# A change to a kernel

A Trainium2 kernel in raw Bass. Each change is traced through the code before it is run; then its result is given, and at the end why.

## The inputs

From the reference program:

~~~python
kernel_name = 'mk_lm_tower_d1_tok_ids2048_r4_dfc9c4'
~~~

The reference program's inputs, by name, type and shape:

~~~text
x: int32 [4, 1024]
L0_tok_W: float32 [32000, 512]
L0_tok_delta_values: float32 [32768]
L0_tok_token_indices: int32 [64]
L0_attn_Wq: float32 [512, 512]
L0_attn_Wk: float32 [512, 128]
L0_attn_Wv: float32 [512, 128]
L0_attn_Wo: float32 [512, 512]
L0_ffn_w1: float32 [2048, 512]
L0_ffn_b1: float32 [2048]
L0_ffn_ln_g: float32 [2048]
L0_ffn_ln_b: float32 [2048]
L0_ffn_w2: float32 [512, 2048]
L0_ffn_b2: float32 [512]
~~~

## The kernel

This version passes the check below. Parts that the changes do not touch are left out, as marked.

~~~python
from contextlib import ExitStack
import concourse.bass as bass
from concourse import mybir
F32 = mybir.dt.float32
BF16 = mybir.dt.bfloat16
I32 = mybir.dt.int32
U32 = mybir.dt.uint32
ALU = mybir.AluOpType
ACT = mybir.ActivationFunctionType
AX = mybir.AxisListType.X
P = 128
BATCH, SEQ = 4, 1024
TOKENS = BATCH * SEQ
VOCAB, D = 32000, 512
N_TRAIN = 64
HEADS, KV_HEADS, HD = 32, 8, 16
REP = HEADS // KV_HEADS
INNER = 2048
EPS = 1e-5
ROUND = 1.5 * 2.0 ** 23
DC = D // P
TB = SEQ // P
NT = TOKENS // P
IC = INNER // P
HC = HEADS * HD // P
BANK = 512
QH = SEQ // BANK
UC = INNER // BANK
Q_PARTS = (0, 0, 0, 1, 1, 2)
K_PARTS = (0, 1, 2, 0, 1, 0)
PART_ROWS = len(Q_PARTS) * HD
MAX_ROWS = 2
# ... lines 33 to 38 stand in the diff
S1_BLOCKS = REP * TB * QH
S1_LEAD = 6
def plan_stage1(share):
    last = (KV_HEADS - 1) * GROUP_ITEMS - S1_LEAD
    rate = S1_BLOCKS * (KV_HEADS - 1) / (sum(share(x) for x in range(last)) or 1)
    done, total = [], 0.0
    for x in range(last):
        total += rate * share(x)
        done.append(total)
    ahead = max(S1_BLOCKS * g - done[g * GROUP_ITEMS - S1_LEAD - 1] for g in range(1, KV_HEADS))
    order, at, used = [], {}, 0
    pending = []
    for x in range(-1, last + 3):
        until = S1_BLOCKS * KV_HEADS if x >= last else int(S1_BLOCKS + ahead + (done[x] if x >= 0 else 0) + 0.999)
        events = [("max", g, S1_BLOCKS) for due, g in pending if due <= x]
        pending = [(due, g) for due, g in pending if due > x]
        for block in range(used, min(until, S1_BLOCKS * KV_HEADS)):
            g, i = divmod(block, S1_BLOCKS)
            events.append(("block", g, i))
            if i == S1_BLOCKS - 1 and g == 0:
                events.append(("max", 0, S1_BLOCKS))
            elif i == S1_BLOCKS - 1:
                pending.append((x + 2, g))
            used = block + 1
        for event in events:
            blocks = used_blocks(order) + (event[0] == "block")
            at.setdefault(x, []).append((len(order),) + event)
            order.append(event + (blocks,))
    return order, at
def used_blocks(order):
    return order[-1][3] if order else 0
class Names:
    pass
def semaphores(nc, stack):
    def sem(name):
        return stack.enter_context(nc.semaphore(name))
# ... lines 75 to 85 left out
    batch = Names()
    batch.gather = gather
    batch.x_row = sem("x_row_loaded")
    batch.idx = sem("indices_copied")
    batch.hot = sem("one_hot_ready")
    batch.delta = sem("delta_in_psum")
    batch.h0 = sem("h0_ready")
    batch.h0_stored = sem("h0_stored")
    batch.p_vec = sem("project_vector_chain")
    batch.p_var = sem("variance_ready")
    batch.p_rstd = sem("rstd_ready")
    batch.p_norm = sem("normalised_ready")
    batch.x_tr = sem("x_transposes_in_psum")
    batch.x_t = sem("x_t_ready")
    batch.v_ps = sem("v_in_psum")
    batch.v_sb = sem("v_ready")
    batch.v_const = sem("v_ones_set")
    batch.qk_ps = sem("qk_in_psum")
    batch.qk_hi = sem("qk_high_ready")
    batch.qk_r1 = sem("qk_remainder_ready")
    batch.qk_mid = sem("qk_middle_ready")
    batch.qk_lo = sem("qk_low_ready")
    batch.part_st = [sem(f"qk_parts_stored{i}") for i in range(2)]
    batch.qk_load = [sem(f"qk_parts_loaded{i}") for i in range(QK_SLOTS)]
    batch.ones = sem("score_ones_set")
    batch.s1 = sem("stage1_in_psum")
    batch.s1_read = sem("stage1_read")
    batch.a_vec = sem("attend_vector_chain")
    batch.negmax = sem("negmax_ready")
    batch.mrow = sem("max_rows_ready")
    batch.mrow_st = sem("max_rows_stored")
    batch.mrow_ld = sem("max_rows_loaded")
    batch.s2 = sem("stage2_in_psum")
    batch.exp = sem("exp_ready")
    batch.pv = sem("pv_done")
    batch.o = sem("outputs_ready")
    batch.sum_st = sem("sums_stored")
    batch.sum_ld = sem("sums_loaded")
    batch.rec = sem("reciprocals_ready")
    batch.rec_st = sem("reciprocals_stored")
    batch.rec_ld = sem("reciprocals_loaded")
    batch.on = sem("outputs_normalised")
    batch.at = sem("attn_t_landed")
    batch.f_h = [sem(f"h0_loaded{t}") for t in range(TB)]
    batch.wo = sem("wo_in_psum")
    batch.h1 = sem("h1_ready")
    batch.h1_b2 = sem("h1_plus_b2_ready")
    batch.f_vec = sem("ffn_vector_chain")
    batch.f_pool = sem("ffn_pool_chain")
    batch.g_stats = sem("g_stats_ready")
    batch.y_max = sem("y_absmax_ready")
    batch.f_var = sem("h1_variance_ready")
    batch.f_r0 = sem("h1_rstd_ready")
    batch.x2 = sem("x2_ready")
    batch.x2_ss = sem("x2_squares_ready")
    batch.x2_r = sem("x2_rms_ready")
    batch.xq = sem("xq_ready")
    batch.xq_tr = sem("xq_transposes_in_psum")
    batch.xq_t = sem("xq_t_ready")
    batch.u_ps = sem("u_in_psum")
    batch.u = sem("u_ready")
    batch.tanh = sem("tanh_ready")
    batch.silu = sem("silu_ready")
    batch.gelu = sem("gelu_ready")
    batch.g_var = sem("g_variance_ready")
    batch.y = sem("y_ready")
    batch.y_ss = sem("y_squares_ready")
    batch.y_r = sem("y_rms_ready")
    batch.y_qs = sem("y_scale_ready")
    batch.y_shift = sem("y_shifted_ready")
    batch.yq = sem("yq_ready")
    batch.yq_tr = sem("yq_transposes_in_psum")
    batch.yq_t = sem("yq_t_ready")
    batch.o_ps = sem("ffn_out_in_psum")
    batch.f_o = sem("ffn_out_ready")
    batch.out_st = [sem(f"out_stored{i}") for i in range(4)]
    last = sem("batch_last")
# ... lines 163 to 165 left out
def set_up(nc, S, M, A):
    with ExitStack() as ctx:
        def sb(name, shape, dt=F32):
            return ctx.enter_context(nc.sbuf_tensor(name, shape, dt))
# ... lines 170 to 183 left out
        block = ctx.enter_context(nc.Block())
        @block.sync
        def _(sp):
            sp.dma_start(rows_of_stage(stage, DC), rows_of(A.w1t)).then_inc(S.ffn_w[0], 16)
            sp.dma_start(xc_i[:], A.x_col).then_inc(S.small, 16)
            for half in range(2):
                rows = slice(half * N_TRAIN, (half + 1) * N_TRAIN)
                sp.dma_start(t_i[rows, :], A.tokens).then_inc(S.small, 16)
                sp.dma_start(dl[rows, :], A.delta_t).then_inc(S.small, 16)
            for dst, src in ((M.wq, A.wq), (M.wk, A.wk), (M.wv, A.wv), (M.wo, A.wo)):
                sp.dma_start(dst[:], rows_of(src)).then_inc(S.proj_w, 16)
            for dst, src in ((M.b1, A.b1), (M.ln_g, A.ln_g), (M.ln_b, A.ln_b), (M.b2, A.b2)):
                sp.dma_start(dst[:], src.partition_broadcast(P)).then_inc(S.proj_w, 16)
# ... lines 197 to 200 left out
        def _(pool):
            pool.memset(M.ident[:], 0.0).then_inc(S.const, 1)
            pool.memset(M.neg_half[:], -0.5).then_inc(S.const, 1)
# ... lines 204 to 207 left out
            for w in range(2):
                pool.wait_ge(S.abs_sum, w + 1)
                pool.partition_all_reduce(abs_tot[:, w:w + 1], abs_sum[:, w:w + 1], P,
                                          bass.bass_isa.ReduceOp.add).then_inc(S.abs_tot, 1)
        @block.vector
        def _(dve):
            n = [0]
            def link(ins):
                n[0] += 1
                ins.then_inc(S.vec, 1)
                dve.wait_ge(S.vec, n[0])
# ... lines 219 to 238 left out
            for w, dst in enumerate((M.w1q, M.w2q)):
# ... lines 240 to 242 left out
                dve.tensor_reduce(abs_sum[:, w:w + 1], abs_part[:], AX, ALU.add).then_inc(S.abs_sum, 1)
# ... lines 244 to 247 left out
                link(dve.tensor_scalar(M.w_dq[:, w:w + 1], M.w_mean[:, w:w + 1], 1.0 / 127.0, None, ALU.mult))
                link(dve.tensor_scalar(stage[:], stage[:], w_scale[:, w:w + 1], 1.0, ALU.mult, ALU.min))
                link(dve.tensor_scalar(stage[:], stage[:], -1.0, ROUND, ALU.max, ALU.add))
                last = dve.tensor_scalar(dst[:].rearrange("p c n -> p (c n)"), stage[:], ROUND, None,
                                         ALU.subtract)
# ... lines 253 to 259 stand in the diff
        def ps(name, shape, dt=F32):
            return ctx.enter_context(nc.psum_tensor(name + tag, shape, dt))
        x_i = sb("x_i", [P, SEQ], I32)
        x_f = sb("x_f", [P, SEQ])
        x_n = sb("x_n", [P, SEQ])
        hot = sb("hot", [P, SEQ], BF16)
# ... lines 266 to 268 left out
        veps = sb("p_veps", [P, TB])
        rstd = sb("p_rstd_sb", [P, TB])
        xn = sb("xn", [P, 2, D])
# ... lines 272 to 298 stand in the diff
            pool.wait_ge(S.idx, 1)
            for t in range(TB):
                pool.indirect_dma_start(out=h[:, t, :], out_offset=None, in_=A.W,
                                        in_offset=bass.IndirectOffsetOnAxis(ap=M.idx_b[:, t:t + 1], axis=0),
                                        ).then_inc(S.gather[t], 16)
# ... lines 304 to 318 stand in the diff
            def link(ins):
                n[0] += 1
                ins.then_inc(S.p_vec, 1)
                dve.wait_ge(S.p_vec, n[0])
            dve.wait_ge(S.x_row, 16)
            link(dve.tensor_copy(x_f[:], x_i[:]))
            link(dve.tensor_scalar(x_n[:], x_f[:], 0.0, float(VOCAB), ALU.is_lt, ALU.mult))
            link(dve.tensor_tensor(x_f[:], x_f[:], x_n[:], ALU.add))
            link(dve.tensor_scalar(x_f[:], x_f[:], 0.0, float(VOCAB - 1), ALU.max, ALU.min))
            dve.tensor_scalar(hot[:], x_f[:], M.tok[:], None, ALU.is_equal).then_inc(S.hot, 1)
# ... lines 329 to 335 stand in the diff
                dve.tensor_scalar(veps[:, t:t + 1], mv[:, t, 1:2], EPS, None, ALU.add).then_inc(S.p_var, 1)
            def normalise(t):
                dve.wait_ge(S.p_rstd, t + 1)
                if t >= 2:
                    dve.wait_ge(S.x_tr, t - 1)
                dve.tensor_scalar(xn[:, t % 2, :], h[:, t, :], mv[:, t, 0:1], rstd[:, t:t + 1],
                                  ALU.subtract, ALU.mult).then_inc(S.p_norm, 1)
            def remainder(i):
                scale = HD ** -0.5 if qk_items[i][1] < HC else 1.0
                dve.wait_ge(S.qk_hi, i + 1)
                if i >= 2:
                    dve.wait_ge(S.qk_lo, i - 1)
                dve.scalar_tensor_tensor(out=r1[:, i % 2, :], in0=ps_q[:, i % 2, :], scalar=scale,
                                         in1=parts[:, i % 2, 0, :], op0=ALU.mult,
                                         op1=ALU.subtract).then_inc(S.qk_r1, 1)
            for t in range(TB + 1):
                if t < TB:
# ... lines 353 to 360 stand in the diff
                act.wait_ge(S.x_tr, t + 1)
                act.activation(x_t[:, :, t * P:(t + 1) * P],
                               ps_t[:, t % 2, :].rearrange("p (c t) -> p c t", c=DC), ACT.Copy).then_inc(S.x_t, 1)
            def copy_v(t):
                act.wait_ge(S.v_ps, t + 1)
                if t == 0:
                    act.wait_ge(S.v_const, 2)
                act.activation(M.v[:, t, :, 1:1 + HD],
                               ps_v[:, 0:KV_HEADS * HD].rearrange("p (g d) -> p g d", g=KV_HEADS),
                               ACT.Copy).then_inc(S.v_sb, 1)
            def split(i):
                scale = HD ** -0.5 if qk_items[i][1] < HC else 1.0
                act.wait_ge(S.qk_ps, i + 1)
                if i >= 2:
                    act.wait_ge(S.part_st[i % 2], i // 2 * 16)
# ... lines 376 to 393 stand in the diff
                if t >= 2:
                    pe.wait_ge(S.x_t, t - 1)
                for c in range(DC):
                    last = pe.transpose(ps_t[:, t % 2, c * P:(c + 1) * P], xn[:, t % 2, c * P:(c + 1) * P],
                                        M.ident[:])
                last.then_inc(S.x_tr, 1)
            def values(t):
                pe.wait_ge(S.x_t, t + 1)
                if t >= 1:
                    pe.wait_ge(S.v_sb, t)
                for c in range(DC):
                    last = pe.matmul(ps_v[:, 0:KV_HEADS * HD], x_t[:, c, t * P:(t + 1) * P], M.wv[:, c, :],
                                     start=(c == 0), stop=(c == DC - 1))
                last.then_inc(S.v_ps, 1)
            def queries_keys(i):
                half, m = qk_items[i]
                w = M.wq[:, :, m * P:(m + 1) * P] if m < HC else M.wk[:]
                if i >= 2:
                    pe.wait_ge(S.qk_r1, i - 1)
                for c in range(DC):
                    last = pe.matmul(ps_q[:, i % 2, :], w[:, c, :], x_t[:, c, half * BANK:(half + 1) * BANK],
                                     start=(c == 0), stop=(c == DC - 1))
# ... lines 416 to 543 stand in the diff
                    ffn.rms_x2(t)
                for t in beside(AT_NORM + 2, x):
                    ffn.add_b2(t)
                for t in beside(AT_SILU, x):
                    ffn.silu(t)
                for t in beside(AT_STATS_G + UC, x):
# ... lines 550 to 556 stand in the diff
            def link(ins):
# ... lines 558 to 600 stand in the diff
                    ffn.stats_h1(t)
# ... lines 602 to 620 left out
                for t in beside(AT_QUANT_Y, x):
# ... lines 622 to 636 stand in the diff
                    act.wait_ge(S.pv, tile - 1)
                act.wait_ge(S.s2, x + 1)
                act.activation(probs[:, tile % 2, 2 * pair:2 * pair + 2, :], ps_s2[:, x % 2, :, :],
# ... lines 640 to 642 left out
            for x in range(ITEMS):
# ... lines 644 to 656 left out
                for half in range(2):
                    for t in beside(AT_YT + 2 * half + 1, x):
                        ffn.copy_yq_t(t, half)
                if x >= SEG_ITEMS and x % SEG_ITEMS == 1:
                    outputs(x // SEG_ITEMS - 1)
# ... lines 662 to 689 stand in the diff
                    pe.wait_ge(S.mrow_ld, 16 * (g + 1))
                if x >= 2:
# ... lines 692 to 699 stand in the diff
                g, kt = tile // TB // QH, tile % TB
                pe.wait_ge(S.exp, 2 * (tile + 1))
                if kt == 0 and tile >= TB:
                    pe.wait_ge(S.o, tile // TB)
                for j in range(REP):
                    last = pe.matmul(ps_o[j * VW:(j + 1) * VW, :], M.v[:, kt, g, :], probs[:, tile % 2, j, :],
                                     start=(kt == 0), stop=(kt == TB - 1), skip_group_check=True)
# ... lines 707 to 719 stand in the diff
                if x % 2 == 1 and x > 1:
                    weigh(x // 2 - 1)
            weigh(ITEMS // 2 - 1)
FFN_PERIOD = 26
# ... lines 724 to 746 left out
def ffn_share(x):
# ... lines 748 to 753 left out
def ffn_uses_at(x):
    pieces = []
    for t in range(TB):
        at = x - FFN_PERIOD * t
# ... lines 758 to 769 left out
    bank, before, last, count = {}, {}, {}, {}
    for use in order:
# ... lines 772 to 774 left out
        bank[use], before[use], last[k] = k, last.get(k), use
    return bank, before
def read_of(S, use):
    kind, t, n = use
# ... lines 779 to 783 left out
    F.bank, F.before = plan
    F.h1 = sb("h1", [P, slots["h1"], D])
    F.at = sb("at", [P, slots["at"], HC, P])
# ... lines 787 to 799 left out
    F.veps, F.r0, F.ss, F.mx = (sb("c_" + n, [P, TB]) for n in ("veps", "r0", "ss", "mx"))
# ... lines 801 to 809 left out
    steps = Names()
# ... lines 811 to 825 left out
    steps.load, steps.store, steps.wait_stores = load, store, wait_stores
    return steps
def ffn_gpsimd(pool, S, M, F):
    steps = Names()
    n = [0]
    def link(ins):
        n[0] += 1
        ins.then_inc(S.f_pool, 1)
        pool.wait_ge(S.f_pool, n[0])
# ... lines 835 to 861 left out
    steps.rstd_h1, steps.rms_x2, steps.add_b2, steps.silu = rstd_h1, rms_x2, add_b2, silu
    steps.scale_g, steps.rms_y = scale_g, rms_y
    return steps
def ffn_vector(dve, S, M, F, link):
    steps = Names()
# ... lines 867 to 935 left out
    steps.residual, steps.stats_h1, steps.norm_x2, steps.max_x2 = residual, stats_h1, norm_x2, max_x2
    steps.scale_x2, steps.quantise_x2, steps.dequantise_u = scale_x2, quantise_x2, dequantise_u
    steps.stats_g, steps.variance_g, steps.max_y = stats_g, variance_g, max_y
    steps.scale_y, steps.quantise_y, steps.finish = scale_y, quantise_y, finish
    return steps
def ffn_scalar(act, S, M, F):
    steps = Names()
# ... lines 943 to 972 left out
    def copy_yq_t(t, half):
# ... lines 974 to 976 left out
        act.activation(F.yq_t[:, t % ys, half * 2 * BANK:(half + 1) * 2 * BANK],
                       F.banks[:, F.bank["yt", t, half], :].bitcast(BF16), ACT.Copy).then_inc(S.yq_t, 1)
    steps.square_x2, steps.copy_xq_t, steps.tanh, steps.gelu = square_x2, copy_xq_t, tanh, gelu
    steps.square_y, steps.round_y, steps.copy_yq_t = square_y, round_y, copy_yq_t
    return steps
def ffn_tensor(pe, S, M, F):
    steps = Names()
    ats, qs, ys = (F.slots[k] for k in ("at", "xq", "yq"))
    def bank(use):
        if F.before[use] is not None:
            pe.wait_ge(*read_of(S, F.before[use]))
        return F.banks[:, F.bank[use], :]
    def project_out(t, c):
# ... lines 990 to 992 left out
        last = pe.matmul(F.banks[:, F.bank["wo", t, 0], :], F.at[:, t % ats, c, :], M.wo[:, c, :],
                         start=(c == 0), stop=(c == HC - 1))
        if c == HC - 1:
            last.then_inc(S.wo, 1)
    def transpose_xq(t):
# ... lines 998 to 1001 left out
        last.then_inc(S.xq_tr, 1)
    def product_1(t, n):
        out = bank(("u", t, n))
        pe.wait_ge(S.xq_t, t + 1)
        for c in range(DC):
            last = pe.matmul(out, F.xq_t[:, t % qs, c * P:(c + 1) * P], M.w1q[:, c, n * BANK:(n + 1) * BANK],
                             start=(c == 0), stop=(c == DC - 1))
        last.then_inc(S.u_ps, 1)
    def transpose_yq(t, half):
        out = bank(("yt", t, half)).bitcast(BF16)
        pe.wait_ge(S.yq, t + 1)
        for c in range(IC // 2):
            ic = half * IC // 2 + c
            last = pe.transpose(out[:, c * P:(c + 1) * P], F.yq[:, t % ys, ic * P:(ic + 1) * P], M.ident_bf[:])
        last.then_inc(S.yq_tr, 1)
    def product_2(t, half):
        if half == 0:
            bank(("f2", t, 0))
        pe.wait_ge(S.yq_t, 2 * t + half + 1)
        for c in range(half * IC // 2, (half + 1) * IC // 2):
            last = pe.matmul(F.banks[:, F.bank["f2", t, 0], :], F.yq_t[:, t % ys, c * P:(c + 1) * P],
                             M.w2q[:, c, :], start=(c == 0), stop=(c == IC - 1), skip_group_check=True)
        if half == 1:
            last.then_inc(S.o_ps, 1)
    def run(kind, t, n, piece):
        if kind == "wo":
            project_out(t, piece)
        elif kind == "xt":
            transpose_xq(t)
        elif kind == "u":
            product_1(t, n)
        elif kind == "yt":
            transpose_yq(t, n)
        else:
            product_2(t, piece)
    steps.run = run
    return steps
def feed_forward(nc, S, M, A, b, tag):
    with ExitStack() as ctx:
        def sb(name, shape, dt=F32):
            return ctx.enter_context(nc.sbuf_tensor(name + tag, shape, dt))
        def steps(*stages):
            return [(stage, s - lag) for s in range(TB + max(lag for _, lag in stages))
                    for stage, lag in stages if 0 <= s - lag < TB]
        banks = ctx.enter_context(nc.psum_tensor("ffn_banks" + tag, [P, 8, BANK], F32))
        kinds = steps(("wo", 0), ("xt", 2), ("u", 2), ("yt", 5), ("f2", 5))
        order = [(kind, t, n) for kind, t in kinds for n in range({"u": UC, "yt": 2}.get(kind, 1))]
        F = ffn_memory(sb, banks, plan_banks(order, {"wo": (0,), "xt": (1,), "u": (2, 3, 4), "yt": (5, 6),
                                                     "f2": (7,)}), slots=FFN_SLOTS_ALONE)
# ... lines 1051 to 1062 stand in the diff
                stage(t)
        @block.vector
        def _(dve):
            n = [0]
            def link(ins):
# ... lines 1068 to 1073 stand in the diff
                    for stage in per_chunk:
                        for c in range(UC):
                            stage(t, c)
                return run
# ... lines 1078 to 1084 left out
        def _(act):
# ... lines 1086 to 1093 left out
        def _(pe):
# ... lines 1095 to 1098 left out
def lm_tower(nc, x_row, x_col, W, delta_t, tokens, wq, wk, wv, wo, w1t, b1, ln_g, ln_b, w2t, b2, out):
    with ExitStack() as ctx:
        setup, batch, batch_range = semaphores(nc, ctx)
        def sb(name, shape, dt=F32):
            return ctx.enter_context(nc.sbuf_tensor(name, shape, dt))
        def dram(name, shape, dt=F32):
            return nc.dram_tensor(name, shape, dt, kind="Internal").ap()
        A = Names()
        A.x_row = x_row
        A.x_col = x_col
        A.W = W
        A.delta_t = delta_t
        A.tokens = tokens
        A.wq = wq
        A.wk = wk
        A.wv = wv
        A.wo = wo
        A.w1t = w1t
        A.b1 = b1
        A.ln_g = ln_g
        A.ln_b = ln_b
        A.w2t = w2t
        A.b2 = b2
        A.out = out
        A.attn_dram = dram("attn_dram", [HEADS * HD, TOKENS])
        A.h_dram = dram("h_dram", [TOKENS, D])
        A.q_dram = dram("q_dram", [3, HC, P, SEQ], BF16)
        A.k_dram = dram("k_dram", [3, P, SEQ], BF16)
        A.max_dram = dram("max_dram", [MAX_ROWS, REP * SEQ], BF16)
        A.sum_dram = dram("sum_dram", [REP * SEQ])
        A.rec_dram = dram("rec_dram", [REP * SEQ])
        M = Names()
        M.ident = sb("ident", [P, P])
        M.ident_bf = sb("ident_bf", [P, P], BF16)
        M.neg_half = sb("neg_half", [P, 1])
        M.round_c = sb("round_c", [P, 1])
        M.idx_all = sb("idx_all", [P, NT], U32)
        M.idx_b = sb("idx_b", [P, TB], U32)
        M.tok = sb("tok", [P, 1])
# ... lines 1138 to 1147 left out
        M.w1q = sb("w1q", [P, DC, INNER], BF16)
        M.w2q = sb("w2q", [P, IC, D], BF16)
# ... lines 1150 to 1163 stand in the diff
    import concourse.bacc as _bacc
    from concourse import mybir as _mybir
# ... lines 1166 to 1189 left out
~~~

## The check

Each version is built for the chip and then run in the instruction-level simulator with its race detector on. The run must end, and the outputs must be finite and agree with the reference within bounds. A version can fail by a data race, a semaphore race, a deadlock, NaN or inf, wrong values, a read of memory that it has not written, or a refusal by the build. The simulator fills memory that was never written with NaN and refuses most reads of bytes that still belong to an earlier tile.

## Change 1, to the kernel above

~~~diff
--- before.py
+++ after.py
@@ -33,6 +33,7 @@
 SCORE_ROWS = PART_ROWS + MAX_ROWS
 VW = 32
 QK_SLOTS = 3
+QK_LOADS = len(Q_PARTS) * 2 * 16
 SEG_ITEMS = TB * REP // 2
 GROUP_ITEMS = QH * SEG_ITEMS
 ITEMS = KV_HEADS * GROUP_ITEMS
@@ -253,7 +254,119 @@
                 last.then_inc(S.w1_read, 1)
 def rows_of_stage(stage, chunks):
     return stage[:].rearrange("p (c n) -> p c n", c=chunks)
-def project(nc, S, M, A, b, tag):
+def attention_memory(nc, ctx, S1, tag):
+    T = Names()
+    T.q6 = [ctx.enter_context(nc.sbuf_tensor(f"q6_{i}" + tag, [SCORE_ROWS, REP, SEQ], BF16)) for i in range(QK_SLOTS)]
+    T.k6 = [ctx.enter_context(nc.sbuf_tensor(f"k6_{i}" + tag, [SCORE_ROWS, SEQ], BF16)) for i in range(QK_SLOTS)]
+    T.half_max = ctx.enter_context(nc.sbuf_tensor("half_max" + tag, [P, 2, S1_BLOCKS], F32))
+    T.neg_max = ctx.enter_context(nc.sbuf_tensor("neg_max" + tag, [P, REP * TB], F32))
+    T.neg_max_bf = ctx.enter_context(nc.sbuf_tensor("neg_max_bf" + tag, [P, MAX_ROWS * REP * TB], BF16))
+    T.max_rows = ctx.enter_context(nc.sbuf_tensor("max_rows" + tag, [MAX_ROWS * REP * TB, P], BF16))
+    T.ps_s1 = ctx.enter_context(nc.psum_tensor("ps_s1" + tag, [P, 2, BANK], F32))
+    T.order, T.at = S1
+    return T
+def stage1_sync(sp, S, A, T):
+    steps = Names()
+    def load_qk(g):
+        slot = g % QK_SLOTS
+        if g >= QK_SLOTS:
+            sp.wait_ge(S.s2, GROUP_ITEMS * (g - QK_SLOTS + 1))
+        m, r0 = g // 2, (g % 2) * REP * HD
+        for i in range(len(Q_PARTS)):
+            rows = slice(i * HD, (i + 1) * HD)
+            src = A.q_dram[Q_PARTS[i], m, r0:r0 + REP * HD, :].rearrange("(j d) t -> d j t", j=REP)
+            sp.dma_start(T.q6[slot][rows], src).then_inc(S.qk_load[slot], 16)
+            sp.dma_start(T.k6[slot][rows], A.k_dram[K_PARTS[i], g * HD:(g + 1) * HD, :],
+                         ).then_inc(S.qk_load[slot], 16)
+    def place_max(g):
+        sp.wait_ge(S.mrow, g + 1)
+        sp.dma_start(A.max_dram.rearrange("r (a t) -> (r a) t", t=P), T.max_rows[:]).then_inc(S.mrow_st, 16)
+        sp.wait_ge(S.mrow_st, 16 * (g + 1))
+        sp.dma_start(T.q6[g % QK_SLOTS][PART_ROWS:SCORE_ROWS].rearrange("r j t -> r (j t)"),
+                     A.max_dram).then_inc(S.mrow_ld, 16)
+    steps.load_qk, steps.place_max = load_qk, place_max
+    return steps
+def stage1_vector(dve, S, T, link):
+    def stage1_max(use, g, i):
+        dve.wait_ge(S.s1, use + 1)
+        dve.tensor_reduce(T.half_max[:, g % 2, i:i + 1], T.ps_s1[:, use % 2, :], AX, ALU.max).then_inc(S.s1_read, 1)
+    def negate(g):
+        dve.wait_ge(S.s1_read, (g + 1) * S1_BLOCKS)
+        link(dve.tensor_reduce(T.neg_max[:], T.half_max[:, g % 2, :].rearrange("p (a h) -> p a h", h=QH), AX,
+                               ALU.max, negate=True))
+        link(dve.tensor_copy(T.neg_max_bf[:, 0:REP * TB], T.neg_max[:]))
+        dve.tensor_tensor(T.neg_max_bf[:, REP * TB:], T.neg_max[:], T.neg_max_bf[:, 0:REP * TB],
+                          ALU.subtract).then_inc(S.negmax, 1)
+    def copy_max_rows(use, g):
+        dve.wait_ge(S.s1, use + 1)
+        if g >= 1:
+            dve.wait_ge(S.mrow_st, 16 * g)
+        dve.tensor_copy(T.max_rows[:], T.ps_s1[:, use % 2, :].bitcast(BF16)[0:MAX_ROWS * REP * TB, 0:P],
+                        ).then_inc(S.mrow, 1)
+    def run(use, kind, g, i):
+        if kind == "max":
+            copy_max_rows(use, g)
+            return
+        stage1_max(use, g, i)
+        if i == S1_BLOCKS - 1:
+            negate(g)
+    return run
+def stage1_tensor(pe, S, M, T):
+    def run(use, kind, g, i):
+        if use >= 2:
+            last_kind, last_g, _, blocks = T.order[use - 2]
+            if last_kind == "max":
+                pe.wait_ge(S.mrow, last_g + 1)
+            else:
+                pe.wait_ge(S.s1_read, blocks)
+        bank, slot = T.ps_s1[:, use % 2, :], g % QK_SLOTS
+        if kind == "max":
+            pe.wait_ge(S.negmax, g + 1)
+            pe.transpose(bank.bitcast(BF16)[0:MAX_ROWS * REP * TB, 0:P], T.neg_max_bf[:],
+                         M.ident_bf[:]).then_inc(S.s1, 1)
+            return
+        if i == 0:
+            pe.wait_ge(S.qk_load[slot], QK_LOADS * (g // QK_SLOTS + 1))
+        j, t, half = i // (TB * QH), i // QH % TB, i % QH
+        pe.matmul(bank, T.q6[slot][0:PART_ROWS, j, t * P:(t + 1) * P],
+                  T.k6[slot][0:PART_ROWS, half * BANK:(half + 1) * BANK], start=True, stop=True).then_inc(S.s1, 1)
+    return run
+def output_sync(sp, S, A, M, first_token, earlier):
+    steps = Names()
+    def spread_sums(g):
+        n = g + earlier
+        sp.dma_start(A.sum_dram.rearrange("(j t) -> j t", j=REP), M.o[0:P:VW, g % 2, :]).then_inc(S.sum_st, 16)
+        sp.wait_ge(S.sum_st, 16 * (n + 1))
+        sp.dma_start(M.sums[:], A.sum_dram.rearrange("(p n) -> p n", p=P)).then_inc(S.sum_ld, 16)
+    def place_reciprocals(g):
+        n = g + earlier
+        sp.wait_ge(S.rec, n + 1)
+        sp.dma_start(A.rec_dram.rearrange("(p n) -> p n", p=P), M.rec[:]).then_inc(S.rec_st, 16)
+        sp.wait_ge(S.rec_st, 16 * (n + 1))
+        if n >= 1:
+            sp.wait_ge(S.on, n)
+        for j in range(REP):
+            sp.dma_start(M.rec_rows[j * VW:(j + 1) * VW, :],
+                         A.rec_dram[j * SEQ:(j + 1) * SEQ].partition_broadcast(VW)).then_inc(S.rec_ld, 16)
+    def place_outputs(g):
+        sp.wait_ge(S.on, g + earlier + 1)
+        for j in range(REP):
+            row = (g * REP + j) * HD
+            sp.dma_start(A.attn_dram[row:row + HD, bass.ds(first_token, SEQ)],
+                         M.on[j * VW + 1:j * VW + 1 + HD, :]).then_inc(S.at, 16)
+    steps.spread_sums, steps.place_reciprocals, steps.place_outputs = spread_sums, place_reciprocals, place_outputs
+    return steps
+def normalise_outputs(pool, S, M, g, n):
+    pool.wait_ge(S.rec_ld, 16 * REP * (n + 1))
+    if n >= 1:
+        pool.wait_ge(S.at, 16 * REP * n)
+    pool.tensor_tensor(M.on[:], M.o[:, g % 2, :], M.rec_rows[:], ALU.mult).then_inc(S.on, 1)
+def reciprocals(dve, S, M, n):
+    dve.wait_ge(S.sum_ld, 16 * (n + 1))
+    if n >= 1:
+        dve.wait_ge(S.rec_st, 16 * n)
+    dve.reciprocal(M.rec[:], M.sums[:]).then_inc(S.rec, 1)
+def project(nc, S, M, A, T, b, tag, with_tail):
     with ExitStack() as ctx:
         def sb(name, shape, dt=F32):
             return ctx.enter_context(nc.sbuf_tensor(name + tag, shape, dt))
@@ -272,27 +385,50 @@
         x_t = sb("x_t", [P, DC, SEQ])
         r1 = sb("r1", [P, 2, BANK])
         parts = sb("parts", [P, 2, 3, BANK], BF16)
-        ps_d = ps("ps_d", [P, 2, BANK])
+        ps_d = ps("ps_d", [P, BANK])
         ps_t = ps("ps_t", [P, 2, BANK])
         ps_v = ps("ps_v", [P, BANK])
         ps_q = ps("ps_q", [P, 2, BANK])
         block = ctx.enter_context(nc.Block())
-        qk_items = [(half, m) for half in range(QH) for m in range(HC + 1)]
-        half_tiles = TB // QH
+        qk_items = [(0, 0), (0, HC), (0, 1), (0, 2), (1, 0), (1, HC), (0, 3), (1, 1), (1, 2), (1, 3)]
+        GROUP0_ITEMS = 6
+        first_tile = TB // QH + 1
+        beside_tiles = TB + 1 - first_tile
+        def item_after(x):
+            i = GROUP0_ITEMS + (x - 2) // 12
+            return i if x % 12 == 2 and i < len(qk_items) else None
+        stage1_uses = T.at[-1]
         @block.sync
         def _(sp):
+            tail = output_sync(sp, S, A, M, b * SEQ - SEQ, 1 - KV_HEADS)
+            if with_tail:
+                tail.spread_sums(KV_HEADS - 1)
             sp.dma_start(x_i[:], A.x_row[bass.ds(b * SEQ, SEQ)].partition_broadcast(P)).then_inc(S.x_row, 16)
             for t in range(TB):
                 sp.wait_ge(S.h0, t + 1)
                 sp.dma_start(A.h_dram[bass.ds(b * SEQ + t * P, P), :], h[:, t, :]).then_inc(S.h0_stored, 16)
+                if with_tail and t == 0:
+                    tail.place_reciprocals(KV_HEADS - 1)
+                if with_tail and t == 3:
+                    tail.place_outputs(KV_HEADS - 1)
+            stage1 = stage1_sync(sp, S, A, T)
             for n, (half, m) in enumerate(qk_items):
                 sp.wait_ge(S.qk_lo, n + 1)
                 cols = slice(half * BANK, (half + 1) * BANK)
                 dst = A.q_dram[:, m, :, cols] if m < HC else A.k_dram[:, :, cols]
                 sp.dma_start(dst.rearrange("s p t -> p s t"), parts[:, n % 2]).then_inc(S.part_st[n % 2], 16)
+                if n == GROUP0_ITEMS - 1:
+                    for i in range(2):
+                        sp.wait_ge(S.part_st[i], GROUP0_ITEMS // 2 * 16)
+                    stage1.load_qk(0)
+            stage1.load_qk(1)
+            stage1.place_max(0)
             sp.wait_ge(S.h0_stored, TB * 16)
             for i in range(2):
                 sp.wait_ge(S.part_st[i], len(qk_items) // 2 * 16)
+            if with_tail:
+                sp.wait_ge(S.at, 16 * REP)
+            sp.wait_ge(S.mrow_ld, 16)
         @block.gpsimd
         def _(pool):
             pool.tensor_copy(M.idx_b[:], M.idx_all[:, bass.ds(b * TB, TB)]).then_inc(S.idx, 1)
@@ -304,15 +440,21 @@
             pool.memset(M.v[:], 0.0).then_inc(S.v_const, 1)
             pool.wait_ge(S.v_const, 1)
             pool.memset(M.v[:, :, :, 0:1], 1.0).then_inc(S.v_const, 1)
-            for t in range(TB):
-                pool.wait_ge(S.p_var, t + 1)
-                pool.tensor_tensor(rstd[:, t:t + 1], veps[:, t:t + 1], M.neg_half[:], ALU.pow).then_inc(S.p_rstd, 1)
-            for n in range(len(qk_items)):
+            def low_part(n):
                 pool.wait_ge(S.qk_mid, n + 1)
                 if n >= 2:
                     pool.wait_ge(S.part_st[n % 2], n // 2 * 16)
                 pool.tensor_tensor(parts[:, n % 2, 2, :], r1[:, n % 2, :], parts[:, n % 2, 1, :],
                                    ALU.subtract).then_inc(S.qk_lo, 1)
+            for t in range(TB):
+                pool.wait_ge(S.p_var, t + 1)
+                pool.tensor_tensor(rstd[:, t:t + 1], veps[:, t:t + 1], M.neg_half[:], ALU.pow).then_inc(S.p_rstd, 1)
+                if with_tail and t == 2:
+                    normalise_outputs(pool, S, M, KV_HEADS - 1, 0)
+                if t >= first_tile + 2:
+                    low_part(t - first_tile - 2)
+            for n in range(beside_tiles - 3, len(qk_items)):
+                low_part(n)
         @block.vector
         def _(dve):
             n = [0]
@@ -329,7 +471,7 @@
             def embed(t):
                 dve.wait_ge(S.gather[t], b * 16 + 16)
                 dve.wait_ge(S.delta, t + 1)
-                dve.tensor_tensor(h[:, t, :], h[:, t, :], ps_d[:, t % 2, :], ALU.add).then_inc(S.h0, 1)
+                dve.tensor_tensor(h[:, t, :], h[:, t, :], ps_d[:], ALU.add).then_inc(S.h0, 1)
                 dve.wait_ge(S.h0, t + 1)
                 link(dve.bn_stats(stats[:, t, :], h[:, t, :]))
                 link(dve.bn_aggr(mv[:, t, :], stats[:, t, :]))
@@ -353,8 +495,17 @@
                     embed(t)
                 if t >= 1:
                     normalise(t - 1)
-            for i in range(len(qk_items)):
+                if with_tail and t == 0:
+                    reciprocals(dve, S, M, 0)
+                if t >= first_tile + 2:
+                    remainder(t - first_tile - 2)
+            for i in range(beside_tiles - 2, GROUP0_ITEMS):
                 remainder(i)
+            stage1 = stage1_vector(dve, S, T, link)
+            for x, (use, kind, g, i) in enumerate(stage1_uses):
+                stage1(use, kind, g, i)
+                if item_after(x) is not None:
+                    remainder(item_after(x))
         @block.scalar
         def _(act):
             def copy_x_t(t):
@@ -376,18 +527,22 @@
                 act.activation(parts[:, i % 2, 0, :], ps_q[:, i % 2, :], ACT.Copy, scale=scale).then_inc(S.qk_hi, 1)
                 act.wait_ge(S.qk_r1, i + 1)
                 act.activation(parts[:, i % 2, 1, :], r1[:, i % 2, :], ACT.Copy).then_inc(S.qk_mid, 1)
-            for t in range(TB):
-                copy_x_t(t)
-                copy_v(t)
-            for i in range(len(qk_items)):
+            for t in range(TB + 1):
+                if t < TB:
+                    copy_x_t(t)
+                if t >= 1:
+                    copy_v(t - 1)
+                if t > first_tile:
+                    split(t - first_tile - 1)
+            for i in range(beside_tiles - 1, len(qk_items)):
                 split(i)
         @block.tensor
         def _(pe):
             def add_delta(t):
-                if t >= 2:
-                    pe.wait_ge(S.h0, t - 1)
-                pe.matmul(ps_d[:, t % 2, :], hot[:, t * P:(t + 1) * P], M.d_hm[:], start=True, stop=False)
-                pe.matmul(ps_d[:, t % 2, :], hot[:, t * P:(t + 1) * P], M.d_lo[:], start=False,
+                if t >= 1:
+                    pe.wait_ge(S.h0, t)
+                pe.matmul(ps_d[:], hot[:, t * P:(t + 1) * P], M.d_hm[:], start=True, stop=False)
+                pe.matmul(ps_d[:], hot[:, t * P:(t + 1) * P], M.d_lo[:], start=False,
                           stop=True).then_inc(S.delta, 1)
             def transposes(t):
                 pe.wait_ge(S.p_norm, t + 1)
@@ -416,128 +571,80 @@
                 last.then_inc(S.qk_ps, 1)
             pe.wait_ge(S.hot, 1)
             add_delta(0)
-            for t in range(TB):
+            for t in range(TB + 1):
                 if t + 1 < TB:
                     add_delta(t + 1)
-                transposes(t)
-                values(t)
-            for i in range(len(qk_items)):
+                if t < TB:
+                    transposes(t)
+                if t >= 1:
+                    values(t - 1)
+                if t >= first_tile:
+                    queries_keys(t - first_tile)
+            for i in range(beside_tiles, GROUP0_ITEMS):
                 queries_keys(i)
-def attend(nc, S, M, A, b, tag, with_ffn):
+            stage1 = stage1_tensor(pe, S, M, T)
+            for x, (use, kind, g, i) in enumerate(stage1_uses):
+                stage1(use, kind, g, i)
+                if item_after(x) is not None:
+                    queries_keys(item_after(x))
+def attend(nc, S, M, A, T, b, tag, with_ffn):
     with ExitStack() as ctx:
         def sb(name, shape, dt=F32):
             return ctx.enter_context(nc.sbuf_tensor(name + tag, shape, dt))
         def ps(name, shape, dt=F32):
             return ctx.enter_context(nc.psum_tensor(name + tag, shape, dt))
-        q6 = [sb(f"q6_{i}", [SCORE_ROWS, REP, SEQ], BF16) for i in range(QK_SLOTS)]
-        k6 = [sb(f"k6_{i}", [SCORE_ROWS, SEQ], BF16) for i in range(QK_SLOTS)]
-        half_max = sb("half_max", [P, 2, S1_BLOCKS])
-        neg_max = sb("neg_max", [P, REP * TB])
-        neg_max_bf = sb("neg_max_bf", [P, MAX_ROWS * REP * TB], BF16)
-        max_rows = sb("max_rows", [MAX_ROWS * REP * TB, P], BF16)
         probs = sb("probs", [P, 2, REP, BANK])
-        o = sb("o", [P, 2, SEQ])
-        on = sb("on", [P, SEQ])
-        sums = sb("sums", [P, REP * SEQ // P])
-        rec = sb("rec", [P, REP * SEQ // P])
-        rec_rows = sb("rec_rows", [P, SEQ])
-        ps_s1 = ps("ps_s1", [P, 2, BANK])
         ps_s2 = ps("ps_s2", [P, 2, 2, BANK])
         ps_o = ps("ps_o", [P, BANK])
         F = None
-        s1_order, s1_at = plan_stage1(ffn_share if with_ffn else lambda x: 1)
+        earlier = 1 if with_ffn else 0
         if with_ffn:
             banks = ps("ffn_banks", [P, 1, BANK])
             order = [use[:3] for x in range(ITEMS) for use in ffn_uses_at(x) if use[3] == 0]
             F = ffn_memory(sb, banks, plan_banks(order, {kind: (0,) for kind in ("wo", "xt", "u", "yt", "f2")}),
                            slots=FFN_SLOTS_BESIDE)
         block = ctx.enter_context(nc.Block())
-        LOADS = len(Q_PARTS) * 2 * 16
         def beside(schedule, x):
             return [t for t in range(TB) if x == schedule + FFN_PERIOD * t] if with_ffn else []
         @block.sync
         def _(sp):
-            def load_qk(g):
-                slot = g % QK_SLOTS
-                if g >= QK_SLOTS:
-                    sp.wait_ge(S.s2, GROUP_ITEMS * (g - QK_SLOTS + 1))
-                m, r0 = g // 2, (g % 2) * REP * HD
-                for i in range(len(Q_PARTS)):
-                    rows = slice(i * HD, (i + 1) * HD)
-                    src = A.q_dram[Q_PARTS[i], m, r0:r0 + REP * HD, :].rearrange("(j d) t -> d j t", j=REP)
-                    sp.dma_start(q6[slot][rows], src).then_inc(S.qk_load[slot], 16)
-                    sp.dma_start(k6[slot][rows], A.k_dram[K_PARTS[i], g * HD:(g + 1) * HD, :],
-                                 ).then_inc(S.qk_load[slot], 16)
-            def place_max(g):
-                sp.wait_ge(S.mrow, g + 1)
-                sp.dma_start(A.max_dram.rearrange("r (a t) -> (r a) t", t=P), max_rows[:]).then_inc(S.mrow_st, 16)
-                sp.wait_ge(S.mrow_st, 16 * (g + 1))
-                sp.dma_start(q6[g % QK_SLOTS][PART_ROWS:SCORE_ROWS].rearrange("r j t -> r (j t)"),
-                             A.max_dram).then_inc(S.mrow_ld, 16)
-            def spread_sums(g):
-                sp.wait_ge(S.o, QH * (g + 1))
-                sp.dma_start(A.sum_dram.rearrange("(j t) -> j t", j=REP), o[0:P:VW, g % 2, :]).then_inc(S.sum_st, 16)
-                sp.wait_ge(S.sum_st, 16 * (g + 1))
-                sp.dma_start(sums[:], A.sum_dram.rearrange("(p n) -> p n", p=P)).then_inc(S.sum_ld, 16)
-            def place_reciprocals(g):
-                sp.wait_ge(S.rec, g + 1)
-                sp.dma_start(A.rec_dram.rearrange("(p n) -> p n", p=P), rec[:]).then_inc(S.rec_st, 16)
-                sp.wait_ge(S.rec_st, 16 * (g + 1))
-                if g >= 1:
-                    sp.wait_ge(S.on, g)
-                for j in range(REP):
-                    sp.dma_start(rec_rows[j * VW:(j + 1) * VW, :],
-                                 A.rec_dram[j * SEQ:(j + 1) * SEQ].partition_broadcast(VW)).then_inc(S.rec_ld, 16)
-            def place_outputs(g):
-                sp.wait_ge(S.on, g + 1)
-                for j in range(REP):
-                    row = (g * REP + j) * HD
-                    sp.dma_start(A.attn_dram[row:row + HD, bass.ds(b * SEQ, SEQ)],
-                                 on[j * VW + 1:j * VW + 1 + HD, :]).then_inc(S.at, 16)
+            stage1 = stage1_sync(sp, S, A, T)
+            outputs = output_sync(sp, S, A, M, b * SEQ, earlier)
             if with_ffn:
                 ffn = ffn_sync(sp, S, A, F, b * SEQ - SEQ)
-            load_qk(0)
-            load_qk(1)
             if with_ffn:
                 ffn.load(0)
-            place_max(0)
             for x in range(ITEMS):
                 g, y = x // GROUP_ITEMS, x % GROUP_ITEMS
                 if y == 1 and g + 2 < KV_HEADS:
-                    load_qk(g + 2)
+                    stage1.load_qk(g + 2)
                 if y == 3 and g >= 1:
-                    spread_sums(g - 1)
+                    sp.wait_ge(S.o, QH * g)
+                    outputs.spread_sums(g - 1)
                 if y == 7 and g >= 1:
-                    place_reciprocals(g - 1)
+                    outputs.place_reciprocals(g - 1)
                 if y == 12 and g >= 1:
-                    place_outputs(g - 1)
+                    outputs.place_outputs(g - 1)
                 for t in beside(AT_LOAD, x):
                     ffn.load(t)
                 for t in beside(AT_FINISH, x):
                     ffn.store(t)
-                for _, kind, group, _ in s1_at.get(x, ()):
+                for _, kind, group, _ in T.at.get(x, ()):
                     if kind == "max":
-                        place_max(group)
-            spread_sums(KV_HEADS - 1)
-            place_reciprocals(KV_HEADS - 1)
-            place_outputs(KV_HEADS - 1)
-            sp.wait_ge(S.at, 16 * REP * KV_HEADS)
+                        stage1.place_max(group)
+            sp.wait_ge(S.at, 16 * REP * (KV_HEADS - 1 + earlier))
             if with_ffn:
                 ffn.wait_stores()
         @block.gpsimd
         def _(pool):
-            def normalise(g):
-                pool.wait_ge(S.rec_ld, 16 * REP * (g + 1))
-                if g >= 1:
-                    pool.wait_ge(S.at, 16 * REP * g)
-                pool.tensor_tensor(on[:], o[:, g % 2, :], rec_rows[:], ALU.mult).then_inc(S.on, 1)
             for slot in range(QK_SLOTS):
-                pool.memset(k6[slot][PART_ROWS:SCORE_ROWS, :], 1.0).then_inc(S.ones, 1)
+                pool.memset(T.k6[slot][PART_ROWS:SCORE_ROWS, :], 1.0).then_inc(S.ones, 1)
             if with_ffn:
                 ffn = ffn_gpsimd(pool, S, M, F)
             for x in range(ITEMS):
                 if x >= GROUP_ITEMS and x % GROUP_ITEMS == 10:
-                    normalise(x // GROUP_ITEMS - 1)
+                    g = x // GROUP_ITEMS - 1
+                    normalise_outputs(pool, S, M, g, g + earlier)
                 for t in beside(AT_STATS, x):
                     ffn.rstd_h1(t)
                 for t in beside(AT_SQUARE_X2, x):
@@ -550,7 +657,6 @@
                     ffn.scale_g(t)
                 for t in beside(AT_SQUARE_Y, x):
                     ffn.rms_y(t)
-            normalise(KV_HEADS - 1)
         @block.vector
         def _(dve):
             n = [0]
@@ -558,43 +664,14 @@
                 n[0] += 1
                 ins.then_inc(S.a_vec, 1)
                 dve.wait_ge(S.a_vec, n[0])
-            def stage1_max(use, g, i):
-                dve.wait_ge(S.s1, use + 1)
-                dve.tensor_reduce(half_max[:, g % 2, i:i + 1], ps_s1[:, use % 2, :], AX,
-                                  ALU.max).then_inc(S.s1_read, 1)
-            def negate(g):
-                dve.wait_ge(S.s1_read, (g + 1) * S1_BLOCKS)
-                link(dve.tensor_reduce(neg_max[:], half_max[:, g % 2, :].rearrange("p (a h) -> p a h", h=QH), AX,
-                                       ALU.max, negate=True))
-                link(dve.tensor_copy(neg_max_bf[:, 0:REP * TB], neg_max[:]))
-                dve.tensor_tensor(neg_max_bf[:, REP * TB:], neg_max[:], neg_max_bf[:, 0:REP * TB],
-                                  ALU.subtract).then_inc(S.negmax, 1)
-            def copy_max_rows(use, g):
-                dve.wait_ge(S.s1, use + 1)
-                if g >= 1:
-                    dve.wait_ge(S.mrow_st, 16 * g)
-                dve.tensor_copy(max_rows[:], ps_s1[:, use % 2, :].bitcast(BF16)[0:MAX_ROWS * REP * TB, 0:P],
-                                ).then_inc(S.mrow, 1)
-            def stage1_at(x):
-                for use, kind, g, i in s1_at.get(x, ()):
-                    if kind == "block":
-                        stage1_max(use, g, i)
-                        if i == S1_BLOCKS - 1:
-                            negate(g)
-                    else:
-                        copy_max_rows(use, g)
-            def reciprocals(g):
-                dve.wait_ge(S.sum_ld, 16 * (g + 1))
-                if g >= 1:
-                    dve.wait_ge(S.rec_st, 16 * g)
-                dve.reciprocal(rec[:], sums[:]).then_inc(S.rec, 1)
+            stage1 = stage1_vector(dve, S, T, link)
             if with_ffn:
                 ffn = ffn_vector(dve, S, M, F, link)
-            stage1_at(-1)
             for x in range(ITEMS):
-                stage1_at(x)
+                for use in T.at.get(x, ()):
+                    stage1(*use)
                 if x >= GROUP_ITEMS and x % GROUP_ITEMS == 6:
-                    reciprocals(x // GROUP_ITEMS - 1)
+                    reciprocals(dve, S, M, x // GROUP_ITEMS - 1 + earlier)
                 for t in beside(AT_RESIDUAL, x):
                     ffn.residual(t)
                 for t in beside(AT_STATS, x):
@@ -622,15 +699,14 @@
                     ffn.quantise_y(t)
                 for t in beside(AT_FINISH, x):
                     ffn.finish(t)
-            reciprocals(KV_HEADS - 1)
         @block.scalar
         def _(act):
             def outputs(seg):
                 g, half = seg // QH, seg % QH
                 act.wait_ge(S.pv, TB * (seg + 1))
                 if g >= 2:
-                    act.wait_ge(S.on, g - 1)
-                act.activation(o[:, g % 2, half * BANK:(half + 1) * BANK], ps_o[:], ACT.Copy).then_inc(S.o, 1)
+                    act.wait_ge(S.on, g - 1 + earlier)
+                act.activation(M.o[:, g % 2, half * BANK:(half + 1) * BANK], ps_o[:], ACT.Copy).then_inc(S.o, 1)
             def exponentials(x):
                 tile, pair = x // 2, x % 2
                 if tile >= 2 and pair == 0:
@@ -662,28 +738,7 @@
             outputs(KV_HEADS * QH - 1)
         @block.tensor
         def _(pe):
-            def stage1_bank(use):
-                if use >= 2:
-                    kind, g, i, blocks = s1_order[use - 2]
-                    if kind == "max":
-                        pe.wait_ge(S.mrow, g + 1)
-                    else:
-                        pe.wait_ge(S.s1_read, blocks)
-            def stage1(uses):
-                for use, kind, g, i in uses:
-                    stage1_bank(use)
-                    slot = g % QK_SLOTS
-                    if kind == "max":
-                        pe.wait_ge(S.negmax, g + 1)
-                        pe.transpose(ps_s1[:, use % 2, :].bitcast(BF16)[0:MAX_ROWS * REP * TB, 0:P], neg_max_bf[:],
-                                     M.ident_bf[:]).then_inc(S.s1, 1)
-                        continue
-                    if i == 0:
-                        pe.wait_ge(S.qk_load[slot], LOADS * (g // QK_SLOTS + 1))
-                    j, t, half = i // (TB * QH), i // QH % TB, i % QH
-                    pe.matmul(ps_s1[:, use % 2, :], q6[slot][0:PART_ROWS, j, t * P:(t + 1) * P],
-                              k6[slot][0:PART_ROWS, half * BANK:(half + 1) * BANK],
-                              start=True, stop=True).then_inc(S.s1, 1)
+            stage1 = stage1_tensor(pe, S, M, T)
             def stage2(x):
                 g, half, kt, pair = x // GROUP_ITEMS, x // SEG_ITEMS % QH, x // 2 % TB, x % 2
                 if x % GROUP_ITEMS == 0:
@@ -692,8 +747,8 @@
                     pe.wait_ge(S.exp, x - 1)
                 slot = g % QK_SLOTS
                 for i in range(2):
-                    last = pe.matmul(ps_s2[:, x % 2, i, :], k6[slot][:, kt * P:(kt + 1) * P],
-                                     q6[slot][:, 2 * pair + i, half * BANK:(half + 1) * BANK],
+                    last = pe.matmul(ps_s2[:, x % 2, i, :], T.k6[slot][:, kt * P:(kt + 1) * P],
+                                     T.q6[slot][:, 2 * pair + i, half * BANK:(half + 1) * BANK],
                                      start=True, stop=True)
                 last.then_inc(S.s2, 1)
             def weigh(tile):
@@ -707,13 +762,14 @@
                 last.then_inc(S.pv, 1)
             if with_ffn:
                 ffn = ffn_tensor(pe, S, M, F)
-            stage1(s1_at[-1])
             pe.wait_ge(S.ones, QK_SLOTS)
             for x in range(ITEMS):
-                uses = s1_at.get(x, ())
-                stage1(uses[:1])
+                uses = T.at.get(x, ())
+                for use in uses[:1]:
+                    stage1(*use)
                 stage2(x)
-                stage1(uses[1:])
+                for use in uses[1:]:
+                    stage1(*use)
                 if with_ffn:
                     for piece in ffn_uses_at(x):
                         ffn.run(*piece)
@@ -1051,12 +1107,18 @@
         block = ctx.enter_context(nc.Block())
         @block.sync
         def _(sp):
+            tail = output_sync(sp, S, A, M, b * SEQ, 1 - KV_HEADS)
+            tail.spread_sums(KV_HEADS - 1)
+            tail.place_reciprocals(KV_HEADS - 1)
+            tail.place_outputs(KV_HEADS - 1)
+            sp.wait_ge(S.at, 16 * REP)
             ffn = ffn_sync(sp, S, A, F, b * SEQ)
             for stage, t in steps((ffn.load, 0), (ffn.store, 7)):
                 stage(t)
             ffn.wait_stores()
         @block.gpsimd
         def _(pool):
+            normalise_outputs(pool, S, M, KV_HEADS - 1, 0)
             ffn = ffn_gpsimd(pool, S, M, F)
             for stage, t in steps((ffn.rstd_h1, 0), (ffn.rms_x2, 1), (ffn.add_b2, 1), (ffn.silu, 2), (ffn.scale_g, 4),
                                   (ffn.rms_y, 5)):
@@ -1068,6 +1130,7 @@
                 n[0] += 1
                 ins.then_inc(S.f_vec, 1)
                 dve.wait_ge(S.f_vec, n[0])
+            reciprocals(dve, S, M, 0)
             ffn = ffn_vector(dve, S, M, F, link)
             def chunks(*per_chunk):
                 def run(t):
@@ -1150,14 +1213,22 @@
         M.w_mean = sb("w_mean", [P, 2])
         M.w_dq = sb("w_dq", [P, 2])
         M.v = sb("v", [P, TB, KV_HEADS, VW])
+        M.o = sb("o", [P, 2, SEQ])
+        M.on = sb("on", [P, SEQ])
+        M.sums = sb("sums", [P, REP * SEQ // P])
+        M.rec = sb("rec", [P, REP * SEQ // P])
+        M.rec_rows = sb("rec_rows", [P, SEQ])
+        def attention(b, tag, later):
+            stage1 = plan_stage1(ffn_share if later else lambda x: 1)
+            with ExitStack() as shared:
+                T = attention_memory(nc, shared, stage1, tag)
+                project(nc, batch, M, A, T, b, tag, with_tail=later)
+                attend(nc, batch, M, A, T, b, tag, with_ffn=later)
+            nc.all_engine_barrier(sems_to_clear=batch_range)
         set_up(nc, setup, M, A)
-        project(nc, batch, M, A, 0, "_first")
-        attend(nc, batch, M, A, 0, "_first", with_ffn=False)
-        nc.all_engine_barrier(sems_to_clear=batch_range)
+        attention(0, "_first", later=False)
         with nc.Fori(1, BATCH) as b:
-            project(nc, batch, M, A, b, "_loop")
-            attend(nc, batch, M, A, b, "_loop", with_ffn=True)
-            nc.all_engine_barrier(sems_to_clear=batch_range)
+            attention(b, "_loop", later=True)
         feed_forward(nc, batch, M, A, BATCH - 1, "_last")
 def kernel(**inputs):
     import numpy as _np
~~~

### Trace

1. The diff, hunk by hunk.
 - `QK_LOADS` = 6·2·16 = 192 replaces `LOADS`.
 - `attention_memory` allocates q6, k6, half_max, neg_max, neg_max_bf, max_rows and ps_s1 across both phases.
 - The stage-1 and output helpers are factored out, using `T`, `M` and a count n.
 - `project`: ps_d shrinks to one bank, `qk_items` is reordered, query/key work overlaps the tiles, and stage 1 of group 0 and the previous batch's tail move in.
 - `attend`: o, on, sums, rec and rec_rows move to M, counts gain `earlier`, and the last group's output work is removed.
 - `feed_forward`: gains the last batch's tail.
 - `lm_tower`: gains the M tensors and `attention`.

2. PSUM. In project, ps_s1 2 + ps_d 1 + ps_t 2 + ps_v 1 + ps_q 2 = 8 banks. In attend, ps_s1 2 + ps_s2 4 + ps_o 1 + ffn_banks 1 = 8. `feed_forward` takes 8 after T is released. All fit.

3. SBUF in project, bytes per partition. T: q6 24576, k6 6144, small ones 1024, giving 31744. New M tensors: 8192+4096+128+128+4096 = 16640. Older M, with sizes inferred from use where declarations are omitted: about 91 KB. Project's own: x_i/x_f/x_n 12288, hot 2048, h 16384, xn 4096, x_t 16384, r1 4096, parts 6144, small ones, about 62 KB. The total is near 201,000 against about 208 KiB usable (the Trainium skill, SBUF page). It fits by more than 5 KiB. Attend only relocates its buffers. `feed_forward` grows by 16640, and `FFN_SLOTS_ALONE` is left out, so that total cannot be formed.

4. Single ps_d bank. `add_delta(t)` waits `S.h0 >= t`, and h0 reaches t when `embed(t-1)` has read ps_d. For t=1 the wait is 1, for t=7 it is 7. `embed(t)` needs delta ≥ t+1, issued one PE trip ahead. No cycle.

5. Does `queries_keys` read x_t too early? It carries no x_t wait. first_tile = 5 and beside_tiles = 4. At PE t=5, `values(4)` has waited x_t ≥ 5, while item 0 is half 0 and needs tiles 0..3. Items 0..3 are (0,0),(0,4),(0,1),(0,2), all half 0. Item 4, (1,0), comes after `values(7)` waited x_t ≥ 8. Scalar writes of tiles 5..7 land in columns 640 and up, disjoint from 0..511. Closed by the item order.

6. Could the overlap deadlock? Scalar at t=6: copy_x_t(6), copy_v(5), split(0), which blocks on qk_r1 ≥ 1. Vector gives that at t=7 after embed(7) and normalise(6). embed(7) needs delta 8, the first thing PE does at t=6, behind h0 ≥ 7 from embed(6). normalise(6) needs p_rstd 7 (Pool t=6) and x_tr 5. copy_x_t(6) needs x_tr 7, hence p_norm 7, made before remainder(0) in vector's order. copy_v(5) needs values(5), hence x_t 6 and v_sb 5, both present. Next round: normalise(7) at vector t=8 precedes remainder(1); PE t=7 transposes tile 7; scalar t=7 runs split(1). Closed.

7. Are all items covered once? Scalar splits 0,1,2 in its loop, then 3..9. Vector does remainders 0,1, then 2..5, then 6..9 beside stage 1. Pool does low 0 at t=7, then 1..9. PE does 0..3, 4, 5, then 6..9. `item_after` gives 6,7,8,9 at x=2,14,26,38 and None at x=50. `at[-1]` holds at least 64 blocks plus the max. Complete.

8. Slot reuse with items 6..9. `split(6)` waits part_st[0] ≥ 48, the stores of items 0,2,4. `remainder(6)` waits qk_lo ≥ 5 and qk_hi ≥ 7. `queries_keys(6)` waits qk_r1 ≥ 5, already met. At n=5 sync waits both part_st for 48, issues load_qk(0) and proceeds to n=6. PE's first block needs qk_load[0] ≥ 192, for which only items 0..5 are needed, all issued without stage 1. No circular wait.

9. Does load_qk(1) read unwritten DRAM? Its m = 0 and rows are 64..127: items (0,0),(1,0); keys: (0,4),(1,4). All four are within the first six and were waited for. Items 6..9 write m=1,2,3, disjoint. load_qk(2), m=1, is issued in attend after part_st reached 80 twice. If `ahead` puts group-1 blocks in `at[-1]`, PE waits qk_load[1], which sync issues before `place_max(0)`, and mrow comes from use 64. Sound.

10. Stage-1 counters. PE at use 2 waits s1_read ≥ 1; at use 64 s1_read ≥ 63 and negmax ≥ 1; at use 66, if present, mrow ≥ 1. Vector takes the same order. Batch semaphores are not cleared between project and attend, so `use + 1` continues. Project's link shares one n with embed; attend starts a_vec at 0, which project never touched.

11. max rows and ones. `place_max(0)` writes q6[0] rows 96..97 while stage 1 reads rows 0..95, and project ends on mrow_ld ≥ 16. Ones go to k6 rows 96..97 in attend, beside loads into rows 0..95, and stage 2 waits S.ones ≥ 3. Disjoint and ordered.

12. Tail semaphores. After the clear, n = 7 + (1−8) = 0: sum_st 16, sum_ld 16, rec 1, rec_st 16, rec_ld 64, on 1, at 64. Order: sync spread_sums; vector reciprocals after embed(0); sync place_reciprocals after h0 ≥ 1; Pool normalises at t=2; sync place_outputs at t=3. Pool's block at t=2 follows its p_rstd for tile 2, and sync never waits on a later tile before supplying rec_ld. No cycle.

13. Counts in the loop's attend, earlier = 1. Group 0: n=1, sum_st 32, rec 2, on ≥ 1 before rec_rows is rewritten; Pool waits rec_ld 128, at 64. Group 6: n=7, at reaches 512 = 64·(7+1), the final wait. First batch: 64·7 = 448. `outputs` for g=2 waits on ≥ 2: tail plus normalise(0), slot 0's reader. For g=7 it waits 7, normalise(5). For g=1, slot 1's old reader was the tail, finished because project waits at ≥ 64. Matches.

14. The moved read of M.o: nothing now waits S.o = 16 before the tail's DMA reads slot 1. Scalar's final `outputs(15)` writes it in attend, and the tail sits beyond the Block's end and `all_engine_barrier`. Could the write be in flight? The PSUM page of the Trainium skill warns that a sequencer-only increment is no completion signal, while a drain is. The barrier's body is not printed. It guards engine work generally: the semaphores are cleared there. So the printed lines need a completing boundary, and the barrier is the ordering here.

15. Does the FFN read attn_dram early? In the loop, `ffn.load(0)` follows project's at ≥ 64; in feed_forward, `sp.wait_ge(S.at, 16 * REP)` precedes `ffn_sync`. Tokens: b·SEQ−SEQ in project, 3·SEQ at the end, both the finished batch. With b=0 the negative offset is never used, as with_tail is false.

16. Weighing. Every traced count and slot closes. The riskiest access is the tail's read of `M.o[0:P:VW, 1, :]`, closed by the barrier after attend; the other doubt is unseen space in feed_forward. No fault was found on the printed lines, so a pass is forecast.

Verdict before the run: it passes the check (chance of passing: 87 in 100).

### Result

The version passed the check.

## Why change 1 passed

A near version deadlocked:

~~~text
DeadlockException: Deadlock detected!
simulate(): machine quiescent with 18 timeline(s) still parked — deadlock:
  core 0 I-185: parked on SemWait { wait: SyncWait { sync_type: semaphore, id: 122, ant_name: Some("h0_ready"), wait_mode: sem_ge_imm, wait_value: Some(8), wait_reg: None }, receive_overhead_ns: 0 }
  core 0 I-286: parked on SemWait { wait: SyncWait { sync_type: semaphore, id: 136, ant_name: Some("qk_middle_ready"), wait_mode: sem_ge_imm, wait_value: Some(1), wait_reg: None }, receive_overhead_ns: 35 }
[cut]
~~~

From that version to this one:

~~~diff
--- before.py
+++ after.py
@@ -452,7 +452,7 @@
                 if with_tail and t == 2:
                     normalise_outputs(pool, S, M, KV_HEADS - 1, 0)
-                if t > first_tile:
-                    low_part(t - first_tile - 1)
-            for n in range(TB - 1 - first_tile, len(qk_items)):
+                if t >= first_tile + 2:
+                    low_part(t - first_tile - 2)
+            for n in range(beside_tiles - 3, len(qk_items)):
                 low_part(n)
         @block.vector
@@ -498,7 +498,7 @@
                 if with_tail and t == 0:
                     reciprocals(dve, S, M, 0)
-                if t > first_tile:
-                    remainder(t - first_tile - 1)
-            for i in range(beside_tiles - 1, GROUP0_ITEMS):
+                if t >= first_tile + 2:
+                    remainder(t - first_tile - 2)
+            for i in range(beside_tiles - 2, GROUP0_ITEMS):
                 remainder(i)
             stage1 = stage1_vector(dve, S, T, link)
~~~

The change was most likely to break where query/key work is interleaved with the tiles. `remainder(0)` waits `S.qk_hi` ≥ 1, and `split(0)` supplies it at scalar trip 6, after `copy_x_t(6)`. That copy waits `S.x_tr` ≥ 7, so `transposes(6)` must have run, which waits `S.p_norm` ≥ 7. Only `normalise(6)` gives that, at vector trip 7.

In this version `if t >= first_tile + 2` puts `remainder(0)` at trip 7, after `normalise(6)`, so the chain closes. The second round is alike: `normalise(7)` at trip 8 precedes `remainder(1)`.

In the near version `if t > first_tile` put `remainder(0)` at vector trip 6, ahead of `normalise(6)`. Vector, scalar and tensor then wait in a ring. This rule comes from the code: each engine's block waits in program order.

The message fits. `embed(7)` never runs, so a wait for `h0_ready` ≥ 8 stays parked, likely sync's wait before its last h store. Without `remainder(0)` there is no `qk_mid`, so `qk_middle_ready` ≥ 1 is parked, likely in Pool's `low_part(0)` at trip 6. Pool had already issued the `p_rstd` for tile 6, so it is a victim; by the code, moving the vector call alone would open the ring (not run).

The trace in hindsight. Step 6 decided it. It traced `copy_x_t(6)` back through `x_tr` 7 and `p_norm` 7 to `normalise(6)` and noted that this comes before `remainder(0)` in vector's order, which is exactly what the near version broke. Step 14 rested on the unprinted body of `all_engine_barrier` and on a guess that it guards engine work generally; the result settles that the simulator's race detector accepts the tail's read of `M.o` there, and nothing about the chip. Step 3 inferred sizes from left-out declarations and left the `feed_forward` sum open; the build settles that the space suffices.

To carry over. When one pipeline is interleaved with another across engines, trace the first consumer call's wait back through every engine's trip order, and check that this call's own engine has issued the producer that the chain needs before it.
